# A change to a kernel

A Trainium2 kernel in raw Bass. Each change is traced through the code before it is run; then its result is given, and at the end why.

## The inputs

The reference program's inputs, by name, type and shape:

~~~text
x: float32 [64, 128, 512]
ctx_2048: float32 [64, 128, 512]
mask_BxS2_bk0: bool [64, 128]
L0_ffn_G: float32 [512, 8]
L0_ffn_gate_w: float32 [8, 64, 512]
L0_ffn_up_w: float32 [8, 64, 512]
L0_ffn_down_w: float32 [8, 512, 64]
L0_ffn_lora_A: float32 [8, 16, 512]
L0_ffn_lora_B: float32 [8, 512, 16]
~~~

## The kernel

This version passes the check below. Parts that the changes do not touch are left out, as marked.

~~~python
from contextlib import ExitStack
import numpy as np
import concourse.bass as bass
from concourse import mybir
F32 = mybir.dt.float32
F32R = mybir.dt.float32r
BF16 = mybir.dt.bfloat16
I32 = mybir.dt.int32
U32 = mybir.dt.uint32
U8 = mybir.dt.uint8
ALU = mybir.AluOpType
ACT = mybir.ActivationFunctionType
AX = mybir.AxisListType
B, S, D = 64, 128, 512
P = 128
KD = D // P
E, FE, R = 8, 64, 16
TOK = B * S
EPS = 1e-5
BIG = 1e30
SCALE = 1.0 / np.sqrt(float(D))
TB = 4
NB = B // TB
# ... lines 24 to 29 left out
XW, SHIFT, RSTD, W1, ROW1, W2, ROW2, TOKEN = 520, 512, 513, 514, 515, 516, 517, 518
ZW = D + XW
NQ = TOK // P + EP - 1
GU = 2 * FE + R
WE = KD * GU
# ... lines 35 to 46 left out
GP = 32
# ... lines 48 to 55 left out
RX, RC, RE = 11, 6, 16
assert RC % 2 == 0
CG, CT = D, D + E
CW = CT + KD * (S + E)
RO, RS = 9, 12
RI = RO + RS
IDENT, BEFORE, BASE, ROW0, LAST0, IOTA, NEXT, PART, SIGN, LOW, IDS, STRIPS, PACK = np.cumsum(
    [0, P, P, 2 * E, 2 * E, 2 * E, E, SEG, 1, 1, 1, TB, 2 * E]).tolist()
NCONST = PACK + len(GROUPS)
def xattn_moe(nc, x, cc, mask, wg, dn, g, consts, out):
    with ExitStack() as stack:
# ... lines 67 to 74 left out
        bank0, bank1, bank2, bank3 = (bank(f"bank{i}") for i in range(4))
        rd_ps = [stack.enter_context(nc.psum_tensor(f"rd{i}", [P, 1024], F32)) for i in range(2)]
        RD, RG = 256, 768
        xT_ps, sc_ps, pT_ps, rt_ps = bank0, bank1, bank2, bank3
        GMEAN, TABLES, OVER, PROD, STRIP = 128, (64, 256), 448, 0, 128
# ... lines 80 to 84 left out
        g_sb, g_mean = sb("g_sb", [KD, E]), sb("g_mean", [E])
        g_strip, g_parts = sb("g_strip", [KD, GP]), sb("g_parts", [S])
        const_sb = sb("const_sb", [NCONST])
        ident = const_sb[:, IDENT:IDENT + P]
        before, after, ones, tile_of = sb("before", [P], BF16), sb("after", [P], BF16), sb("ones", [P], BF16), sb("tile_of", [B], BF16)
        base = sb("base", [2 * E], BF16)
        nhalf = sb("nhalf", [2, TB])
        pad, zeros = sb("pad", [ZW]), sb("zeros", [S])
        t1 = sb("t1", [2, KG])
        z_own = sb("z_own", [RO, ZW])
        hT = sb("hT", [2, KD, P])
# ... lines 96 to 99 left out
        counts, filled, n_blocks = sb("counts", [2, E], I32), sb("filled", [2, E], I32), sb("n_blocks", [2, E], I32)
        left_i, total127, filled128 = sb("left_i", [2, E], I32), sb("total127", [2, E]), sb("filled128", [2, E])
# ... lines 102 to 105 left out
        lanes, skip = sb("lanes", [2, COVER - KA], BF16), sb("skip", [2, COVER - KA], I32)
        expert, table, first_row = sb("expert", [2]), sb("table", [4]), sb("first_row", [2, NQ], I32)
        packed = sb("packed", [2, len(GROUPS)], I32)
        with ExitStack() as sweep:
            dn_hi = sb_of(sweep, "dn_hi", [2, D])
            x_sb = sb_of(sweep, "x_sb", [RX, D + E])
            cc_sb = sb_of(sweep, "cc_sb", [RC, CW])
            mask_sb, any_sb = sb_of(sweep, "mask_sb", [S], U8), sb_of(sweep, "any_sb", [1])
            bias, valid = sb_of(sweep, "bias", [S + E], BF16), sb_of(sweep, "valid", [B])
# ... lines 115 to 118 left out
            std1 = sb_of(sweep, "std1", [2, TB])
            xn, xnT = sb_of(sweep, "xn", [2, D]), sb_of(sweep, "xnT", [2, KD, P])
            masked, rowmin = sb_of(sweep, "masked", [2, S]), sb_of(sweep, "rowmin", [2, 1])
            prob, rowsum, rinv = sb_of(sweep, "prob", [2, S]), sb_of(sweep, "rowsum", [2, 1]), sb_of(sweep, "rinv", [2, 1])
            pT = sb_of(sweep, "pT", [2, S])
            xe = sb_of(sweep, "xe", [RE, XW])
# ... lines 125 to 135 left out
        x_loaded = [sem(f"x_loaded{i}") for i in range(RX)]
# ... lines 137 to 143 left out
        xT_done, xnT_ready, scores_done = map(sem, ("xT_done", "xnT_ready", "scores_done"))
        any_ready, valid_done, valid_ready, bias_ready = map(sem, ("any_ready", "valid_done", "valid_ready", "bias_ready"))
        masked_ready, prob_ready, rinv_ready = map(sem, ("masked_ready", "prob_ready", "rinv_ready"))
        pT_done, pT_ready, readout_done, x1_ready = map(sem, ("pT_done", "pT_ready", "readout_done", "x1_ready"))
        avg_set, mean_done, mean_ready, g_centred = map(sem, ("avg_set", "mean_done", "mean_ready", "g_centred"))
        strips_done, strips_ready, prod_done, prod_ready, part_ready = map(
            sem, ("strips_done", "strips_ready", "prod_done", "prod_ready", "part_ready"))
# ... lines 151 to 153 left out
        lsum_ready, linv_ready, count_done, place_ready, row_ready, token_ready, weight_ready = map(
            sem, ("lsum_ready", "linv_ready", "count_done", "place_ready", "row_ready", "token_ready", "weight_ready"))
        x1_scattered = [sem(f"x1_scattered{i}") for i in range(RE // TB)]
        total_done, tab_set, tab_step, table_ready, tabT_done, tabT_ready = map(
            sem, ("total_done", "tab_set", "tab_step", "table_ready", "tabT_done", "tabT_ready"))
        over_step, lanes_done, skip_ready = sem("over_step"), sem("lanes_done"), sem("skip_ready")
        padded = [sem(f"padded{k}") for k in range(2)]
        row_loaded = [sem(f"row_loaded{i}") for i in range(RI)]
        row_left = [sem(f"row_left{i}") for i in range(RI)]
        h_ready, hT_done, hT_ready, gu_done, th_ready, t1_ready, gg_ready, ggT_done, hi_ready, lo_ready, again, y_done, z_ready = map(
# ... lines 164 to 169 stand in the diff
            return 16 * (q // ring)
        def all_left(n, slot, ring):
            return 16 * len(range(slot, n, ring))
        early = [(0, 1), (1, 2), (2, TB), (TB, TB + 2), (TB + 2, 2 * TB)]
        def early_group(n):
            return next(i for i, (lo, hi) in enumerate(early) if n < hi)
        def read_ahead(t):
            return {0: [], 1: [4, 5], 2: [6, 7], 3: [8, 9]}.get(t, [t + 6] if t + 6 < B else [])
        def in_sweep(t, stage):
            return 0 <= t - stage < B
# ... lines 180 to 187 left out
        def _(sp):
            def load_x(n):
                if n >= RX:
                    sp.wait_ge(x1_ready, n - RX + 1)
                sp.dma_start(x_sb[:, n % RX, 0:D], x[n]).then_inc(x_loaded[n % RX], 16)
# ... lines 193 to 213 left out
            for n in range(5, B):
# ... lines 215 to 221 left out
                if n % 6 == 4 and (n - 10) // 6 in range(E):
# ... lines 223 to 225 left out
                    sp.dma_start(x1_rows[at:at + P, :], pad[:, D:ZW]).then_inc(padded[0], 16)
# ... lines 227 to 229 left out
            def load_block(q):
                k, at = divmod(q, NQ)
# ... lines 232 to 234 left out
                if k == 0:
                    sp.dma_start(rows_of(q)[:, D:ZW], x1_rows[bass.ds(first, P), :]).then_inc(row_loaded[q % RI], 16)
                else:
                    sp.dma_start(rows_of(q), z_rows[bass.ds(first, P), :]).then_inc(row_loaded[q % RI], 16)
            def scattered(batches):
                for i in range(RE // TB):
                    sp.wait_ge(x1_scattered[i], all_left(batches, i, RE // TB) * TB)
# ... lines 242 to 247 left out
            for q in range(2 * NQ):
# ... lines 249 to 253 left out
                if q == KA:
                    sp.wait_ge(tabT_ready, 2)
                    scattered(NB)
# ... lines 257 to 264 left out
        def _(pe):
            def turn_x(n):
                pe.wait_ge(xn_ready, n + 1)
                if n >= 1:
                    pe.wait_ge(xnT_ready, n)
                for k in range(KD):
                    mm = pe.transpose(xT_ps[:, k * P:(k + 1) * P], xn[:, n % 2, k * P:(k + 1) * P], ident)
                mm.then_inc(xT_done, 1)
            def by_feature(n, k, width):
                at = CT + k * (S + E)
                return cc_sb[:, n % RC, at:at + width]
# ... lines 276 to 292 stand in the diff
                    pe.wait_ge(cc_loaded[n % RC], 16 * (n // RC + 1))
                if i == 0:
                    pe.wait_ge(g_centred, 2)
                else:
                    pe.wait_ge(x1_ready, 2 * i - 1)
                for k in range(0, KD, 2):
                    for j in range(4):
                        mm = pe.matmul(rd_ps[0][j * GP:(j + 1) * GP, STRIP:STRIP + S], g_strip[:, k + j % 2, :], by_feature(2 * i + j // 2, k + j % 2, S),
                                       start=(k == 0), stop=(k == KD - 2))
                mm.then_inc(strips_done, 1)
            def context_by_g(i):
                pe.wait_ge(strips_ready, i + 1)
                pe.matmul(rd_ps[0][:, PROD:PROD + 2 * E], g_parts[:], const_sb[:, STRIPS:STRIPS + 2 * E], start=True, stop=True).then_inc(prod_done, 1)
            def mean_g():
                pe.wait_ge(avg_set, 1)
                pe.wait_ge(g_loaded, 16)
                for k in range(KD):
                    mm = pe.matmul(pT_ps[:, GMEAN:GMEAN + E], avg, g_sb[:, k, :], start=(k == 0), stop=(k == KD - 1))
                mm.then_inc(mean_done, 1)
            def turn_prob(n):
# ... lines 313 to 315 left out
                pe.transpose(pT_ps[:, 0:S], prob[:, n % 2, :], ident).then_inc(pT_done, 1)
# ... lines 317 to 323 left out
            def add_rest(m):
# ... lines 325 to 328 left out
                mm = pe.matmul(counted, after[:], chosen, start=False, stop=False, skip_group_check=True)
                for ahead in range(1, TB):
                    mm = pe.matmul(counted[:, 0:(TB - ahead) * 2 * E], ones[:], chosen[:, ahead * 2 * E:], start=False, stop=(ahead == TB - 1), skip_group_check=True)
                return mm
            def rank(m):
                counted, chosen = rt_ps[:, 0:TB * 2 * E], hot[:, m % 2, :, :].rearrange("p b f -> p (b f)")
                pe.wait_ge(hot_ready, m + 1)
                if m == 0:
                    pe.wait_ge(before_ready, 3)
                    pe.matmul(counted, ones[:], base[:].rearrange("p (b f) -> p b f", b=1).broadcast_to([P, TB, 2 * E]), start=True, stop=False, skip_group_check=True)
# ... lines 339 to 344 left out
                mm = pe.matmul(counted, before[:], chosen, start=False, stop=False, skip_group_check=True)
                for back in range(1, TB):
                    mm = pe.matmul(counted[:, back * 2 * E:], ones[:], chosen[:, 0:(TB - back) * 2 * E], start=False, stop=(back == TB - 1), skip_group_check=True)
                mm.then_inc(count_done, 1)
            def total(m):
                add_rest(m - 1).then_inc(total_done, 1)
            def turn_table(i):
                (lo, hi), (first, last) = blocks_of(i), groups_of(i)
                pe.wait_ge(table_ready, 2 * i + 2)
                for k in range(4):
                    what = const_sb[:, PACK + first:PACK + last] if k < 2 else ident[:, lo:hi]
                    at = TABLES[i] + (k * (last - first) if k < 2 else 2 * (last - first) + (k - 2) * (hi - lo))
                    mm = pe.matmul(rt_ps[:, at:at + what.shape[1]], table[:, k:k + 1].broadcast_to([P, P]), what, start=False, stop=True, skip_group_check=True)
                mm.then_inc(tabT_done, 1)
# ... lines 359 to 365 left out
            pe.matmul(rt_ps[:, 0:B], any_sb[0:B, :].broadcast_to([B, P]), ident[0:B, 0:B], start=True, stop=True).then_inc(valid_done, 1)
            warm_up(WARM[1])
            for t in range(SWEEP):
                if in_sweep(t, 1):
# ... lines 370 to 374 left out
                if in_sweep(t, 2) and t % 2 == 0:
                    context_by_g((t - 2) // 2)
                if in_sweep(t, 0):
                    turn_x(t)
                if in_sweep(t, 2):
                    readout(t - 2)
                if in_sweep(t, 1) and t % 2 == 1:
                    strips_by_g((t - 1) // 2)
                if in_sweep(t, 7) and (t - 7) % TB == 0:
# ... lines 384 to 389 left out
            def turn_h(q):
# ... lines 391 to 396 left out
                for k in range(KD):
                    mm = pe.transpose(hT_ps[q % 2][:, k * P:(k + 1) * P], rows_of(q)[:, k * P:(k + 1) * P], ident)
                mm.then_inc(hT_done, 1)
            word = {}
            def expert_at(q):
                k, at = divmod(q, NQ)
# ... lines 403 to 410 left out
            def gate_up(q, at):
# ... lines 412 to 414 left out
                for k in range(KD):
                    mm = pe.matmul(gu_ps[q % 2][:, 0:GU], hT[:, q % 2, k, :], wg_flat[:, bass.ds(at + k * GU, GU)], start=(k == 0), stop=(k == KD - 1))
                mm.then_inc(gu_done, 1)
# ... lines 418 to 422 left out
            def down(q, at):
# ... lines 424 to 428 left out
                pe.matmul(y_ps[j][:], ggT_a[:, j, :], a_flat[:, bass.ds(at, D)], start=True, stop=False)
                pe.matmul(y_ps[j][:], ggT_b[:, j, :], b_flat[:, bass.ds(at, D)], start=False, stop=True).then_inc(y_done, 1)
# ... lines 431 to 433 left out
            for t in range(TICKS):
                turn, into, gated, back = (in_tick(t, i) for i in range(4))
                if t == 1:
                    pe.wait_ge(part_ready, B)
# ... lines 438 to 451 left out
                if t == RANKED:
                    rank(NB - 1)
                if t == SHARED:
                    total(NB)
# ... lines 456 to 462 left out
        def _(act):
            def keep_xT(n):
                act.wait_ge(xT_done, n + 1)
                if n >= 2:
                    act.wait_ge(scores_done, n - 1)
                act.copy(xnT[:, n % 2, :, :], xT_ps[:].rearrange("p (k s) -> p k s", k=KD)).then_inc(xnT_ready, 1)
            def keep_pT(n):
# ... lines 470 to 472 left out
                act.activation(pT[:, n % 2, :], pT_ps[:, 0:S], ACT.Copy, scale=valid[:, n:n + 1]).then_inc(pT_ready, 1)
            def keep_strips(i):
# ... lines 475 to 477 left out
                act.copy(g_parts[:], rd_ps[0][:, STRIP:STRIP + S]).then_inc(strips_ready, 1)
# ... lines 479 to 482 left out
            def normalise_x(n):
                m, b = divmod(n, TB)
# ... lines 485 to 490 left out
                act.activation(xn[:, n % 2, :], x_sb[:, n % RX, 0:D], ACT.Identity, scale=norm[:, m % 2, 0, b, 1:2],
                               bias=norm[:, m % 2, 0, b, 0:1]).then_inc(xn_ready, 1)
            def down_hi(i):
# ... lines 494 to 496 left out
                act.activation(dn_hi[:, i % 2, :].bitcast(F32R), dn_part(i).bitcast(F32), ACT.Copy, scale=const_sb[:, SIGN:SIGN + 1]).then_inc(dn_hi_ready, 1)
            def down_left(i):
                act.wait_ge(dn_hi_ready, i + 1)
                act.activation(dn_part(i).bitcast(F32), dn_part(i).bitcast(F32), ACT.Copy, scale=const_sb[:, LOW:LOW + 1]).then_inc(dn_low_left, 1)
            def softmax_exp(n):
                act.wait_ge(masked_ready, n + 1)
                if n >= 2:
                    act.wait_ge(pT_done, n - 1)
# ... lines 505 to 510 stand in the diff
                act.activation(lexp[:], lexp[:], ACT.Exp).then_inc(lexp_ready, 1)
            act.dma_start(mask_sb[0:B, :], mask).then_inc(mask_loaded, 16)
            act.dma_start(const_sb[:], consts).then_inc(const_loaded, 16)
            act.dma_start(g_sb[:], g).then_inc(g_loaded, 16)
            act.wait_ge(const_loaded, 16)
            act.copy(tile_of[:], ident[:, 0:B]).then_inc(before_ready, 1)
            act.copy(before[:], const_sb[:, BEFORE:BEFORE + P]).then_inc(before_ready, 1)
            act.copy(base[:], const_sb[:, BASE:BASE + 2 * E]).then_inc(before_ready, 1)
            normalise_x(0)
            act.wait_ge(valid_done, 1)
            act.copy(valid[:], rt_ps[:, 0:B]).then_inc(valid_ready, 1)
            act.wait_ge(valid_ready, 1)
            for t in range(SWEEP):
                if in_sweep(t, 2) and t % 2 == 0:
                    keep_strips((t - 2) // 2)
                if in_sweep(t, 2):
                    keep_pT(t - 2)
                if in_sweep(t, 2) and t % 2 == 0:
                    keep_prod((t - 2) // 2)
                if t + 2 in SUMS_AT:
                    down_hi(SUMS_AT.index(t + 2))
                if t in SUMS_AT:
                    down_left(SUMS_AT.index(t))
                if in_sweep(t, 0):
                    keep_xT(t)
                if in_sweep(t, 1):
# ... lines 537 to 542 stand in the diff
                row = rows_of(q)
                act.wait_ge(row_loaded[q % RI], 16 * (q // RI + 1))
                act.activation(row[:, 0:D], row[:, D:2 * D], ACT.Identity, scale=row[:, D + RSTD:D + RSTD + 1],
                               bias=row[:, D + SHIFT:D + SHIFT + 1]).then_inc(h_ready, 1)
            def keep_hT(q):
                act.wait_ge(hT_done, q + 1)
                if q >= 2:
                    act.wait_ge(gu_done, q - 1)
                act.copy(hT[:, q % 2, :, :], hT_ps[q % 2][:].rearrange("p (k s) -> p k s", k=KD)).then_inc(hT_ready, 1)
            def half_tanh(q):
# ... lines 553 to 555 left out
                act.activation(th[:, q % 2, :], gu_ps[q % 2][:, 0:FE], ACT.Tanh, scale=0.5).then_inc(th_ready, 1)
# ... lines 557 to 563 left out
            for t in range(TICKS):
# ... lines 565 to 573 left out
                if t == SHARED - 1:
                    router_exp(NB - 1)
        @block.vector
        def _(dve):
            def early_stats(n):
                dve.wait_ge(x_loaded[n % RX], 16 * (n // RX + 1))
                if n >= 2:
                    dve.wait_ge(mv1_ready, n - 1)
                dve.bn_stats(st1[:, n % 2, :], x_sb[:, n % RX, 0:D]).then_inc(st1_done, 1)
# ... lines 583 to 585 left out
            def stats_x(n):
                m, b = divmod(n, TB)
                dve.wait_ge(x_loaded[n % RX], 16 * (n // RX + 1))
                if m >= 4 and b == 0:
                    dve.wait_ge(moment, MOMENTS * (m - 3))
                dve.bn_stats(stats[:, (m - 1) % 2, 0, b, :], x_sb[:, n % RX, 0:D]).then_inc(x_stats, 1)
            def kinds(j):
                return slice(0 if j + 1 < NB else 1, 2)
            def moment_sums(j):
                of = stats[:, j % 2, kinds(j), :, :]
                if j + 1 < NB:
# ... lines 597 to 600 left out
                else:
                    dve.wait_ge(norm_step, 3 * (j - 1))
                    dve.wait_ge(x_norm_ready, 2 * min(j - 1, NB - 2))
                dve.tensor_tensor(apart[:, kinds(j), :], of[:, :, :, 1], of[:, :, :, 4], ALU.subtract).then_inc(moment, 1)
                dve.tensor_tensor(means[:, kinds(j), :], of[:, :, :, 1], of[:, :, :, 4], ALU.add).then_inc(moment, 1)
                dve.tensor_tensor(sums[:, kinds(j), :], of[:, :, :, 2], of[:, :, :, 5], ALU.add).then_inc(moment, 1)
            def moment_square(j):
                dve.wait_ge(moment, MOMENTS * (j - 1) + 1)
                dve.scalar_tensor_tensor(out=apart[:, kinds(j), :], in0=apart[:, kinds(j), :], scalar=D / 4.0, in1=apart[:, kinds(j), :],
                                         op0=ALU.mult, op1=ALU.mult).then_inc(moment, 1)
            def moment_add(j):
                dve.wait_ge(moment, MOMENTS * (j - 1) + 4)
                dve.tensor_tensor(sums[:, kinds(j), :], sums[:, kinds(j), :], apart[:, kinds(j), :], ALU.add).then_inc(moment, 1)
            def moment_var(j):
                dve.wait_ge(moment, MOMENTS * (j - 1) + 5)
                dve.tensor_scalar(var[:, kinds(j), :], sums[:, kinds(j), :], 1.0 / D, EPS, ALU.mult, ALU.add).then_inc(moment, 1)
            def x_norm(m):
                dve.wait_ge(x_scale_ready, m - 1)
                dve.wait_ge(moment, MOMENTS * (m - 1))
                dve.wait_ge(part_ready, TB * (m - 1))
                dve.scalar_tensor_tensor(out=norm[:, m % 2, 0, :, 0], in0=means[:, 0, :], scalar=-0.5, in1=norm[:, m % 2, 0, :, 1],
                                         op0=ALU.mult, op1=ALU.mult).then_inc(x_norm_ready, 1)
                dve.tensor_tensor(std1[:, m % 2, :], var[:, 0, :], norm[:, m % 2, 0, :, 1], ALU.mult).then_inc(x_norm_ready, 1)
            def mask_rows():
                dve.wait_ge(mask_loaded, 16)
                dve.tensor_reduce(any_sb[0:B, :], mask_sb[0:B, :], AX.X, ALU.max).then_inc(any_ready, 1)
                dve.memset(bias[:], 0.0).then_inc(bias_ready, 1)
                dve.wait_ge(any_ready, 1)
                dve.wait_ge(bias_ready, 1)
                dve.tensor_scalar(bias[0:B, 0:S], mask_sb[0:B, :], any_sb[0:B, :], BIG, ALU.subtract, ALU.mult).then_inc(bias_ready, 1)
            def mask_scores(n):
# ... lines 632 to 642 stand in the diff
                    dve.wait_ge(x1_ready, n - 1)
                dve.reciprocal(rinv[:, n % 2, :], rowsum[:, n % 2, :]).then_inc(rinv_ready, 1)
            def add_readout(n):
                m, b = divmod(n, TB)
                dve.wait_ge(rinv_ready, n + 1)
                dve.wait_ge(readout_done, n + 1)
                if n >= RE and b == 0:
                    slots = RE // TB
                    dve.wait_ge(x1_scattered[m % slots], 16 * TB * (m // slots))
                dve.wait_ge(part_ready, n + 1)
                dve.scalar_tensor_tensor(out=xe[:, n % RE, 0:D + E], in0=rd_ps[n % 2][:, RD:RG + E], scalar=rinv[:, n % 2, :], in1=x_sb[:, n % RX, :],
                                         op0=ALU.mult, op1=ALU.add).then_inc(x1_ready, 1)
            def stats_x1(n):
                m, b = divmod(n, TB)
# ... lines 657 to 659 left out
                dve.bn_stats(stats[:, (m + 1) % 2, 1, b, :], xe[:, n % RE, 0:D]).then_inc(x1_stats, 1)
            def slots_of(m):
                at = TB * m % RE
                return slice(at, at + TB)
            def best(n):
                m, b = divmod(n, TB)
# ... lines 666 to 668 left out
                dve.max(top[:, m % 2, b, :], xe[:, n % RE, D:D + E]).then_inc(top_ready, 1)
            def which_best(n):
                m, b = divmod(n, TB)
# ... lines 672 to 674 left out
                dve.max_index(which[:, m % 2, b, :], top[:, m % 2, b, :], xe[:, n % RE, D:D + E]).then_inc(which_ready, 1)
# ... lines 676 to 684 left out
            def choose_hot(m):
# ... lines 686 to 688 left out
                dve.tensor_tensor(hot[:, m % 2, :, :].rearrange("p b (k e) -> p b k e", k=2),
                                  pair[:].rearrange("p b (k o) -> p b k o", o=1).broadcast_to([P, TB, 2, E]),
                                  const_sb[:, IOTA:IOTA + E].rearrange("p (b k e) -> p b k e", b=1, k=1).broadcast_to([P, TB, 2, E]),
                                  ALU.is_equal).then_inc(hot_ready, 1)
            def locate_place(m):
# ... lines 694 to 698 left out
                dve.tensor_tensor(place[:].rearrange("p b k e -> p (b k e)"), counted, hot[:, m % 2, :, :].rearrange("p b f -> p (b f)"),
                                  ALU.mult).then_inc(place_ready, 1)
            def locate_row(m):
                dve.wait_ge(place_ready, m + 1)
                with nc.allow_low_precision(reason="one row number and zeros, exact in float32"):
                    dve.tensor_reduce(xe[:, slots_of(m), ROW1:ROW2 + 1:2].bitcast(I32), place[:], AX.X, ALU.add).then_inc(row_ready, 1)
            def weigh_sum(m):
                dve.wait_ge(lexp_ready, m + 1)
                dve.tensor_reduce(lsum[:], lexp[:, :, 0:E], AX.X, ALU.add).then_inc(lsum_ready, 1)
            def weigh_inverse(m):
                dve.wait_ge(lsum_ready, m + 1)
                dve.reciprocal(linv[:], lsum[:]).then_inc(linv_ready, 1)
            def weigh_row(m):
                own = slots_of(m)
                dve.wait_ge(linv_ready, m + 1)
# ... lines 714 to 721 stand in the diff
                dve.wait_ge(mean_ready, 1)
                dve.tensor_tensor(g_strip[:, :, 0:E], g_sb[:], g_mean[:].rearrange("p (k e) -> p k e", k=1).broadcast_to([P, KD, E]), ALU.subtract).then_inc(g_centred, 1)
            EARLY = 4
            q_here = const_sb[:, PART:PART + 1]
            def per_pass(at, n):
                return const_sb[:, at:at + 2 * n].rearrange("p (k e) -> p k e", k=2)
            def tally():
                return rt_ps[:, 0:2 * E].rearrange("p (k e) -> p k e", k=2)
            def early_counts():
# ... lines 731 to 736 left out
            def early_scan():
                dve.wait_ge(tab_step, 2)
                dve.tensor_scalar(scan[0][:, :, Z:Z + E], filled[:], 1.0, None, ALU.mult).then_inc(tab_step, 1)
                dve.tensor_scalar(filled128[:], filled[:], -float(P), None, ALU.mult).then_inc(tab_step, 1)
# ... lines 741 to 743 left out
            def late_left():
                dve.wait_ge(tab_step, 17)
                dve.tensor_tensor(left_i[:], total127[:], filled128[:], ALU.add).then_inc(tab_step, 1)
# ... lines 747 to 749 left out
            def late_count():
                dve.wait_ge(tab_step, 19)
                dve.tensor_scalar(n_left[:], n_blocks[:], 1.0, None, ALU.mult).then_inc(tab_step, 1)
            def late_sums():
                dve.wait_ge(tab_step, 39)
                dve.tensor_reduce(expert[:], picked[:], AX.X, ALU.add).then_inc(tab_step, 1)
                dve.tensor_reduce(jumps[:], jump[:], AX.X, ALU.add).then_inc(tab_step, 1)
            def overlap_sums():
                dve.wait_ge(over_step, 4)
                dve.tensor_reduce(over[:], jump[:], AX.X, ALU.add).then_inc(over_step, 1)
            def sum_step(done, i, n):
                have, to, step = scan[i % 2], scan[1 - i % 2], 1 << i
                dve.wait_ge(tab_step, done + i)
                dve.tensor_tensor(to[:, :, Z:Z + n], have[:, :, Z:Z + n], have[:, :, Z - step:Z - step + n], ALU.add).then_inc(tab_step, 1)
            def place_blocks(done, n):
                dve.wait_ge(tab_step, done)
                dve.tensor_scalar(past[:, :, 0:n], scan[1][:, :, Z:Z + n], q_here, None, ALU.is_le).then_inc(tab_step, 1)
                dve.tensor_scalar(row_at[:, :, 0:n + 1], scan[1][:, :, Z - 1:Z + n], q_here, -float(P), ALU.subtract, ALU.mult).then_inc(tab_step, 1)
            def place_starts(done, n):
                dve.wait_ge(tab_step, done + 2)
                dve.tensor_tensor(row_at[:, :, 0:n + 1], row_at[:, :, 0:n + 1], starts[:, :, 0:n + 1], ALU.add).then_inc(tab_step, 1)
            def jump_blocks(done, n):
                dve.wait_ge(tab_step, done)
                dve.tensor_tensor(jump[:, :, 0:n], row_at[:, :, 1:n + 1], row_at[:, :, 0:n], ALU.subtract).then_inc(tab_step, 1)
                dve.tensor_tensor(picked[:, :, 0:n], past[:, :, 0:n],
                                  const_sb[:, NEXT:NEXT + n].rearrange("p (k e) -> p k e", k=1).broadcast_to([P, 2, n]), ALU.mult).then_inc(tab_step, 1)
            def jump_past(done, n):
                dve.wait_ge(tab_step, done + 2)
                dve.tensor_tensor(jump[:, :, 0:n], jump[:, :, 0:n], past[:, :, 0:n], ALU.mult).then_inc(tab_step, 1)
                dve.tensor_reduce(expert[:], picked[:, :, 0:n], AX.X, ALU.add).then_inc(tab_step, 1)
            def jump_sums(done, n):
                dve.wait_ge(tab_step, done + 4)
                dve.tensor_reduce(jumps[:], jump[:, :, 0:n], AX.X, ALU.add).then_inc(tab_step, 1)
            def set_table(done):
                dve.wait_ge(tab_step, done)
                dve.tensor_tensor(jumps[:], jumps[:], row_at[:, :, 0], ALU.add).then_inc(tab_step, 1)
                dve.tensor_scalar(table[:, 0:2], expert[:], 1.0, None, ALU.mult).then_inc(table_ready, 1)
            def set_rows(done):
                dve.wait_ge(tab_step, done + 1)
                dve.tensor_scalar(table[:, 2:4], jumps[:], float(NOWHERE), None, ALU.min).then_inc(table_ready, 1)
            def keep_skip():
                dve.wait_ge(lanes_done, 1)
                dve.tensor_scalar(skip[:].rearrange("p k q -> p (k q)"), rt_ps[:, OVER:OVER + 2 * (COVER - KA)], q_here, float(ROWS),
                                  ALU.is_gt, ALU.mult).then_inc(skip_ready, 1)
# ... lines 794 to 800 left out
            dve.memset(zeros[:], 0.0)
# ... lines 802 to 804 left out
            dve.memset(starts[:], float(NOWHERE)).then_inc(tab_set, 1)
            dve.memset(bounds[:], 0.0).then_inc(tab_set, 1)
            early_stats(0)
            early_mean(0)
            early_stats(1)
            early_mean(1)
            mask_rows()
            for n in (2, 3):
                early_stats(n)
                early_mean(n)
# ... lines 815 to 821 stand in the diff
                if in_sweep(t, 3):
                    which_best(t - 3)
                if j is not None:
                    moment_sums(j)
                if in_sweep(t, 2):
                    row_weights(t - 2)
                if j is not None:
                    moment_square(j)
                if in_sweep(t, 6) and (t - 6) % TB == 0:
                    choose_pair((t - 6) // TB)
                if j is not None:
                    moment_add(j)
                if in_sweep(t, 8) and (t - 8) % TB == 0:
# ... lines 835 to 841 stand in the diff
                    early_counts()
                if t == TALLY + 2:
                    sum_step(EARLY, 0, E)
                if t == TALLY + 3:
                    place_blocks(EARLY + 3, E)
                if t == TALLY + 4:
                    jump_past(EARLY + 6, E)
                if t == TALLY + 5:
                    set_rows(EARLY + 11)
                if in_sweep(t, 6) and (t - 6) % TB == 0:
# ... lines 852 to 854 left out
                if in_sweep(t, 8) and (t - 8) % TB == 0:
                    locate_row((t - 8) // TB)
                if in_sweep(t, 9) and (t - 9) % TB == 0:
# ... lines 858 to 874 left out
                if in_sweep(t, 2):
# ... lines 876 to 894 left out
                if in_sweep(t, 2):
                    best(t - 2)
                if t % TB == 2 and t // TB + 1 in range(2, NB):
                    x_norm(t // TB + 1)
                if in_sweep(t, 8) and (t - 8) % TB == 0:
# ... lines 900 to 904 left out
            choose_pair(NB - 1)
            moment_sums(NB)
            choose_hot(NB - 1)
            moment_square(NB)
            moment_add(NB)
            moment_var(NB)
# ... lines 911 to 914 left out
            def gated(q):
# ... lines 916 to 919 left out
                dve.scalar_tensor_tensor(out=halves(t1[:, j, :])[:, 0:3:2, :], in0=halves(th[:, j, :]), scalar=1.0, in1=halves(gu_ps[j][:, 0:FE]),
                                         op0=ALU.add, op1=ALU.mult).then_inc(t1_ready, 1)
# ... lines 922 to 924 left out
                dve.tensor_tensor(gg[:, j, :].rearrange("p (i c) -> p i c", i=2), t1[:, j, :].rearrange("p (i c) -> p i c", i=2),
                                  twice(gu_ps[j][:, FE:GU]), ALU.mult).then_inc(gg_ready, 1)
# ... lines 927 to 934 left out
            def add_expert(q):
                (k, at), row = divmod(q, NQ), rows_of(q)
                weight, to = D + (W1, W2)[k], D + (ROW2, TOKEN)[k]
                dve.wait_ge(y_done, q + 1)
                if KA <= at < COVER:
                    dve.wait_ge(skip_ready, 1)
                    place_at = row[:, to:to + 1].bitcast(I32)
                    dve.tensor_tensor(place_at, place_at, skip[:, k, at - KA:at - KA + 1], ALU.add)
                dve.scalar_tensor_tensor(out=row[:, D:2 * D], in0=y_ps[q % 2][:], scalar=row[:, weight:weight + 1], in1=row[:, D:2 * D],
                                         op0=ALU.mult, op1=ALU.add).then_inc(z_ready, 1)
            dve.memset(t1[:, :, Q:2 * Q], 2.0)
            for t in range(TICKS):
                into, part, back = (in_tick(t, i) for i in (1, 2, 3))
                if into is not None:
                    gated(into)
                if part is not None:
                    gated_lo(part)
                    gated_again(part)
                if back is not None:
                    add_expert(back)
                if t == RANKED + 1:
                    locate_place(NB - 1)
# ... lines 957 to 963 stand in the diff
                    late_counts()
                if t == COUNTED + 1:
                    late_left()
                if t == COUNTED + 2:
                    late_blocks()
                if t == COUNTED + 3:
                    late_count()
                if t == SUMMED:
                    late_sums()
# ... lines 973 to 979 left out
        def _(pool):
            def early_norms(i):
                lo, hi = early[i]
                m, b, done = lo // TB, slice(lo % TB, lo % TB + hi - lo), 5 * i
# ... lines 984 to 986 left out
                pool.tensor_scalar(var[:, 0, b], mv[:, m, b, 1], EPS, None, ALU.add).then_inc(early_step, 1)
                pool.tensor_scalar(neg[:, 0, b], mv[:, m, b, 0], -1.0, None, ALU.mult).then_inc(early_step, 1)
# ... lines 989 to 991 left out
                pool.tensor_tensor(norm[:, m, 0, b, 0], neg[:, 0, b], norm[:, m, 0, b, 1], ALU.mult).then_inc(early_step, 1)
                pool.tensor_tensor(std1[:, m, b], var[:, 0, b], norm[:, m, 0, b, 1], ALU.mult).then_inc(early_step, 1)
# ... lines 994 to 996 left out
                pool.tensor_tensor(norm[:, m % 2, 0, :, 1], var[:, 0, :], nhalf[:, 0, :], ALU.pow).then_inc(x_scale_ready, 1)
            def norms(m):
                own = slice(TB * m % RE, TB * m % RE + TB)
                pool.wait_ge(moment, MOMENTS * (m + 1))
                pool.wait_ge(which_ready, TB * m + TB)
                if m >= 1:
                    pool.wait_ge(norm_step, 3 * m)
                pool.tensor_scalar(neg[:, 1, :], means[:, 1, :], -0.5, None, ALU.mult).then_inc(norm_step, 1)
# ... lines 1005 to 1010 stand in the diff
                pool.wait_ge(norm_step, 3 * m + 3)
                if m >= 1:
                    pool.wait_ge(weight_ready, m)
                pool.tensor_tensor(lexp[:, :, 0:E], mine, mine[:, :, 0:1].broadcast_to([P, TB, E]), ALU.subtract).then_inc(gap_step, 1)
                pool.wait_ge(gap_step, 2 * m + 1)
                pool.tensor_tensor(lexp[:, :, 0:E], lexp[:, :, 0:E], xe[:, own, RSTD:RSTD + 1].broadcast_to([P, TB, E]), ALU.mult).then_inc(gap_step, 1)
            def rows_at(row, at):
                return bass.IndirectOffsetOnAxis(ap=row[:, at:at + 1].bitcast(I32), axis=0)
            def turn_gaps(m):
                pool.wait_ge(gap_step, 2 * m + 2)
                pool.wait_ge(pair_ready, m + 1)
                pool.tensor_tensor(lexp[:, :, E], lexp[:, :, 1], turned[:], ALU.mult).then_inc(turn_step, 1)
                pool.wait_ge(turn_step, 2 * m + 1)
                pool.tensor_tensor(lexp[:, :, E + 1], lexp[:, :, 1], lexp[:, :, E], ALU.subtract).then_inc(turn_step, 1)
            def scatter_x1(n):
                m, row = n // TB, xe[:, n % RE, :]
                pool.wait_ge(row_ready, m + 1)
                pool.wait_ge(norm_step, 3 * m + 3)
                pool.wait_ge(token_ready, m + 1)
                pool.wait_ge(weight_ready, m + 1)
                pool.indirect_dma_start(out=x1_rows[:, :], out_offset=rows_at(row, ROW1), in_=row, in_offset=None,
                                        bounds_check=ROWS - 1, oob_is_err=False).then_inc(x1_scattered[m % (RE // TB)], 16)
            def down_parts(i):
                pool.wait_ge(dn_low_left, i + 1)
                pool.tensor_tensor(dn_part(i), dn_part(i).bitcast(F32), dn_hi[:, i % 2, :], ALU.add).then_inc(dn_ready, 1)
            def scatter_block(q):
                row = rows_of(q)
                pool.wait_ge(z_ready, q + 1)
                if q < NQ:
                    pool.indirect_dma_start(out=z_rows[:, :], out_offset=rows_at(row, D + ROW2), in_=row, in_offset=None,
                                            bounds_check=ROWS - 1, oob_is_err=False).then_inc(row_left[q % RI], 16)
                else:
                    pool.indirect_dma_start(out=out[:, :], out_offset=rows_at(row, D + TOKEN), in_=row[:, D:2 * D], in_offset=None,
                                            bounds_check=TOK - 1, oob_is_err=False).then_inc(row_left[q % RI], 16)
            one, two, others = (slice(Z + i * E, Z + (i + 1) * E) for i in range(3))
            q_here, last_rows, first_rows = const_sb[:, PART:PART + 1], *(
                const_sb[:, at:at + 2 * E].rearrange("p (k e) -> p k e", k=2) for at in (LAST0, ROW0))
            def late_one():
                pool.wait_ge(tab_step, 20)
                pool.tensor_scalar(scan[0][:, :, one], filled128[:], -1.0 / P, None, ALU.mult).then_inc(tab_step, 1)
            def late_two():
                pool.wait_ge(tab_step, 21)
                pool.tensor_scalar(scan[0][:, :, two], n_left[:], 2.0, None, ALU.min).then_inc(tab_step, 1)
                pool.tensor_scalar(starts[:, :, 2 * E:SEG], n_left[:], -float(P), None, ALU.mult).then_inc(tab_step, 1)
            def late_others():
                pool.wait_ge(tab_step, 23)
                pool.tensor_tensor(scan[0][:, :, others], n_left[:], scan[0][:, :, two], ALU.subtract).then_inc(tab_step, 1)
                pool.tensor_tensor(starts[:, :, E:2 * E], starts[:, :, 2 * E:SEG], total127[:], ALU.add).then_inc(tab_step, 1)
            def late_starts():
                pool.wait_ge(tab_step, 25)
                pool.tensor_tensor(starts[:, :, E:2 * E], starts[:, :, E:2 * E], last_rows, ALU.add).then_inc(tab_step, 1)
                pool.tensor_scalar(starts[:, :, 2 * E:SEG], scan[0][:, :, two], float(P), None, ALU.mult).then_inc(tab_step, 1)
            def late_thirds():
                pool.wait_ge(tab_step, 27)
                pool.tensor_tensor(starts[:, :, 2 * E:SEG], starts[:, :, 2 * E:SEG], starts[:, :, E:2 * E], ALU.add).then_inc(tab_step, 1)
            def late_scan(i):
                have, to, step = scan[i % 2], scan[1 - i % 2], 1 << i
                pool.wait_ge(tab_step, 28 + i)
                pool.tensor_tensor(to[:, :, Z:Z + SEG], have[:, :, Z:Z + SEG], have[:, :, Z - step:Z - step + SEG], ALU.add).then_inc(tab_step, 1)
            def late_past():
                pool.wait_ge(tab_step, 33)
                pool.tensor_scalar(past[:], scan[1][:, :, Z:Z + SEG], q_here, None, ALU.is_le).then_inc(tab_step, 1)
                pool.tensor_scalar(row_at[:], scan[1][:, :, Z - 1:Z + SEG], q_here, -float(P), ALU.subtract, ALU.mult).then_inc(tab_step, 1)
            def late_rows():
                pool.wait_ge(tab_step, 35)
                pool.tensor_tensor(row_at[:], row_at[:], starts[:], ALU.add).then_inc(tab_step, 1)
                pool.tensor_tensor(picked[:], past[:], const_sb[:, NEXT:NEXT + SEG].rearrange("p (k e) -> p k e", k=1).broadcast_to([P, 2, SEG]),
                                   ALU.mult).then_inc(tab_step, 1)
            def late_jump():
# ... lines 1080 to 1082 left out
                pool.tensor_tensor(jump[:], jump[:], past[:], ALU.mult).then_inc(tab_step, 1)
            def late_table():
                pool.wait_ge(tab_step, 41)
                pool.tensor_tensor(jumps[:], jumps[:], row_at[:, :, 0], ALU.add).then_inc(tab_step, 1)
                pool.tensor_scalar(table[:, 0:2], expert[:], 1.0, None, ALU.mult).then_inc(table_ready, 1)
                pool.wait_ge(tab_step, 42)
                pool.tensor_scalar(table[:, 2:4], jumps[:], float(NOWHERE), None, ALU.min).then_inc(table_ready, 1)
# ... lines 1090 to 1092 left out
            def overlap_jump():
# ... lines 1094 to 1096 left out
                pool.tensor_tensor(jump[:], jump[:], past[:], ALU.mult).then_inc(over_step, 1)
            def overlap_rows():
# ... lines 1099 to 1102 left out
                pool.tensor_scalar(over[:], over[:], 0.0, float(P), ALU.max, ALU.min).then_inc(over_step, 1)
            def overlap_lanes():
                pool.wait_ge(over_step, 7)
                for k in range(2):
                    pool.tensor_scalar(lanes[:, k, :], ident[:, KA:COVER], over[:, k:k + 1], None, ALU.mult).then_inc(over_step, 1)
            pool.memset(ones[:], 1.0).then_inc(ones_set, 1)
            pool.memset(nhalf[:], -0.5).then_inc(set_up, 1)
            pool.memset(avg, 1.0 / D).then_inc(avg_set, 1)
            pool.memset(pad[:], 0.0).then_inc(pad_set, 1)
            pool.wait_ge(set_up, 1)
            for i in range(len(early)):
                early_norms(i)
            pool.wait_ge(pad_set, 1)
            pool.wait_ge(const_loaded, 16)
            pool.tensor_scalar(after[:], const_sb[:, BEFORE:BEFORE + P], -1.0, 1.0, ALU.mult, ALU.add).then_inc(after_set, 1)
            pool.tensor_scalar(pad[:, D + ROW2:D + TOKEN + 1].bitcast(I32), const_sb[:, PART:PART + 1].broadcast_to([P, 2]), float(ROWS), None, ALU.add).then_inc(pad_set, 1)
            for t in range(SWEEP):
# ... lines 1120 to 1125 stand in the diff
                    norms((t - 6) // TB)
                if in_sweep(t, 7) and (t - 7) % TB == 0:
                    gaps((t - 7) // TB)
                    turn_gaps((t - 7) // TB)
                if t in SUMS_AT:
                    down_parts(SUMS_AT.index(t))
# ... lines 1132 to 1137 stand in the diff
                scatter_block(q)
                if q % 3 == 2 and q // 3 in range(TB):
                    scatter_x1(B - TB + q // 3)
                if q == COUNTED + 1:
                    late_one()
                    late_two()
                if q == COUNTED + 2:
                    late_others()
                if q == COUNTED + 3:
# ... lines 1147 to 1172 left out
def kernel(x, ctx_2048, mask_BxS2_bk0, L0_ffn_G, L0_ffn_gate_w, L0_ffn_up_w, L0_ffn_down_w, L0_ffn_lora_A, L0_ffn_lora_B):
# ... lines 1174 to 1177 left out
    g = np.asarray(L0_ffn_G).reshape(KD, P, E).transpose(1, 0, 2)
    by_feature = ctx.transpose(0, 2, 1).reshape(B, KD, P, S).transpose(0, 2, 1, 3)
    by_feature = np.concatenate([by_feature, np.broadcast_to(g, (B, P, KD, E))], 3).reshape(B, P, KD * (S + E))
    cc = np.concatenate([ctx, np.zeros((B, P, E), np.float32), by_feature], 2)
    gate, up, down, lora_a, lora_b = (np.asarray(w) for w in (L0_ffn_gate_w, L0_ffn_up_w, L0_ffn_down_w, L0_ffn_lora_A, L0_ffn_lora_B))
    into = np.concatenate([gate, up[:, :Q], lora_a, up[:, Q:]], 1)
    into = into.transpose(2, 0, 1).reshape(KD, P, E, GU).transpose(1, 2, 0, 3).reshape(P, E, KD * GU)
    down, lora_b = down.transpose(2, 0, 1), lora_b.transpose(2, 0, 1)
    back = np.stack([np.concatenate([down[:Q], lora_b, lora_b, down[Q:], again], 0) for again in (down[:Q], down[Q:])], 1)
    consts = np.zeros((P, NCONST), np.float32)
# ... lines 1188 to 1201 left out
    consts[:, IDS:IDS + TB] = np.arange(P)[:, None] + P * np.arange(TB)
# ... lines 1203 to 1209 left out
    args.append(nc.dram_tensor("out_x", (TOK, D), F32, kind="ExternalOutput").ap())
    xattn_moe(nc, *args)
    return run_bass_kernel_spmd(nc, [arrays], core_ids=[0]).results[0]["out_x"].reshape(B, S, D)
~~~

## The check

Each version is built for the chip and then run in the instruction-level simulator with its race detector on. The run must end, and the outputs must be finite and agree with the reference within bounds. A version can fail by a data race, a semaphore race, a deadlock, NaN or inf, wrong values, a read of memory that it has not written, or a refusal by the build. The simulator fills memory that was never written with NaN and refuses most reads of bytes that still belong to an earlier tile.

## Change 1, to the kernel above

~~~diff
--- before.py
+++ after.py
@@ -164,6 +164,8 @@
             sem, ("h_ready", "hT_done", "hT_ready", "gu_done", "th_ready", "t1_ready", "gg_ready", "ggT_done", "hi_ready", "lo_ready",
                   "again", "y_done", "z_ready"))
         MOMENTS = 6
+        def scores_of(n):
+            return sc_ps[:, n % 2 * 256:n % 2 * 256 + 256]
         def dn_part(i):
             return (dn_a, dn_b)[i % 2][:, i // 2, 0:D]
         def left(q, ring):
@@ -276,17 +278,17 @@
             def scores(n):
                 pe.wait_ge(xnT_ready, n + 1)
                 pe.wait_ge(cc_loaded[n % RC], 16 * (n // RC + 1))
-                if n >= 1:
-                    pe.wait_ge(masked_ready, n)
-                    pe.wait_ge(part_ready, n)
-                else:
+                if n >= 2:
+                    pe.wait_ge(masked_ready, n - 1)
+                    pe.wait_ge(part_ready, n - 1)
+                if n == 0:
                     pe.wait_ge(bias_ready, 2)
                     pe.wait_ge(before_ready, 1)
-                pe.matmul(sc_ps[:, 0:S + E], tile_of[:, n:n + 1].broadcast_to([P, S]), bias[:], start=True, stop=False)
+                pe.matmul(scores_of(n)[:, 0:S + E], tile_of[:, n:n + 1].broadcast_to([P, S]), bias[:], start=True, stop=False)
                 for k in range(KD):
                     if k == KD // 2 and n >= 1:
                         turn_prob(n - 1)
-                    mm = pe.matmul(sc_ps[:, 0:S + E], xnT[:, n % 2, k, :], by_feature(n, k, S + E), start=False, stop=(k == KD - 1))
+                    mm = pe.matmul(scores_of(n)[:, 0:S + E], xnT[:, n % 2, k, :], by_feature(n, k, S + E), start=False, stop=(k == KD - 1))
                 mm.then_inc(scores_done, 1)
             def strips_by_g(i):
                 for n in (2 * i, 2 * i + 1):
@@ -505,6 +507,10 @@
                     act.wait_ge(rinv_ready, n - 1)
                 act.activation(prob[:, n % 2, :], masked[:, n % 2, :], ACT.Exp, scale=-1.0, bias=rowmin[:, n % 2, :],
                                accum_out=rowsum[:, n % 2, :]).then_inc(prob_ready, 1)
+            def keep_part(n):
+                m, b = divmod(n, TB)
+                act.wait_ge(scores_done, n + 1)
+                act.activation(x_sb[:, n % RX, D:D + E], scores_of(n)[:, S:S + E], ACT.Copy, scale=std1[:, m % 2, b:b + 1]).then_inc(part_ready, 1)
             def router_exp(m):
                 act.wait_ge(gap_step, 2 * m + 2)
                 act.wait_ge(turn_step, 2 * m + 2)
@@ -537,6 +543,8 @@
                     softmax_exp(t - 1)
                 if in_sweep(t, -1):
                     normalise_x(t + 1)
+                if in_sweep(t, 1):
+                    keep_part(t - 1)
                 if in_sweep(t, 8) and (t - 8) % TB == 0:
                     router_exp((t - 8) // TB)
             def normalise(q):
@@ -632,11 +640,8 @@
                 dve.wait_ge(scores_done, n + 1)
                 if n >= 2:
                     dve.wait_ge(prob_ready, n - 1)
-                dve.tensor_tensor_reduce(masked[:, n % 2, :], sc_ps[:, 0:S], zeros[:], -SCALE, 3e38, ALU.add, ALU.min,
+                dve.tensor_tensor_reduce(masked[:, n % 2, :], scores_of(n)[:, 0:S], zeros[:], -SCALE, 3e38, ALU.add, ALU.min,
                                          rowmin[:, n % 2, :]).then_inc(masked_ready, 1)
-            def keep_part(n):
-                m, b = divmod(n, TB)
-                dve.tensor_scalar(x_sb[:, n % RX, D:D + E], sc_ps[:, S:S + E], std1[:, m % 2, b:b + 1], None, ALU.mult).then_inc(part_ready, 1)
             def row_weights(n):
                 dve.wait_ge(prob_ready, n + 1)
                 if n >= 2:
@@ -714,8 +719,6 @@
                 dve.scalar_tensor_tensor(out=xe[:, own, W1:W2 + 1:2], in0=lexp[:, :, E:E + 2], scalar=0.5,
                                          in1=linv[:].rearrange("p (b o) -> p b o", o=1).broadcast_to([P, TB, 2]),
                                          op0=ALU.mult, op1=ALU.mult).then_inc(weight_ready, 1)
-            def number(m):
-                dve.tensor_scalar(xe[:, slots_of(m), TOKEN].bitcast(I32), const_sb[:, IDS:IDS + TB], float(TB * P * m), None, ALU.add).then_inc(token_ready, 1)
             def centre_g():
                 dve.wait_ge(mean_done, 1)
                 dve.tensor_copy(g_mean[:], pT_ps[:, GMEAN:GMEAN + E]).then_inc(mean_ready, 1)
@@ -815,7 +818,6 @@
             for t in range(SWEEP):
                 if in_sweep(t, 1):
                     mask_scores(t - 1)
-                    keep_part(t - 1)
                 j = t // TB if t % TB == 2 and t // TB in range(1, NB) else None
                 if j is not None:
                     stats_x1(t - 3)
@@ -835,7 +837,6 @@
                     locate_place((t - 8) // TB)
                 if in_sweep(t, 9) and (t - 9) % TB == 0:
                     weigh_inverse((t - 9) // TB)
-                    number((t - 9) // TB)
                 if in_sweep(t, 3) and j is None:
                     stats_x1(t - 3)
                 if t == TALLY + 1:
@@ -957,7 +958,6 @@
                     locate_row(NB - 1)
                 if t == SHARED:
                     weigh_sum(NB - 1)
-                    number(NB - 1)
                     weigh_inverse(NB - 1)
                     weigh_row(NB - 1)
                 if t == COUNTED:
@@ -1005,6 +1005,9 @@
                 pool.tensor_tensor(xe[:, own, RSTD], var[:, 1, :], nhalf[:, 1, :], ALU.pow).then_inc(norm_step, 1)
                 pool.wait_ge(norm_step, 3 * m + 2)
                 pool.tensor_tensor(xe[:, own, SHIFT], neg[:, 1, :], xe[:, own, RSTD], ALU.mult).then_inc(norm_step, 1)
+            def number(m):
+                own = slice(TB * m % RE, TB * m % RE + TB)
+                pool.tensor_scalar(xe[:, own, TOKEN].bitcast(I32), const_sb[:, IDS:IDS + TB], float(TB * P * m), None, ALU.add).then_inc(token_ready, 1)
             def gaps(m):
                 mine = top[:, m % 2, :, :]
                 own = slice(TB * m % RE, TB * m % RE + TB)
@@ -1120,6 +1123,8 @@
                 if in_sweep(t, 10):
                     pool.wait_ge(x1_ready, min(t - 2, B))
                     scatter_x1(t - 10)
+                if in_sweep(t, 9) and (t - 9) % TB == 0:
+                    number((t - 9) // TB)
                 if t % TB == 2 and t // TB + 1 in range(2, NB):
                     x_scale(t // TB + 1)
                 if in_sweep(t, 6) and (t - 6) % TB == 0:
@@ -1132,6 +1137,7 @@
             for n in range(SWEEP - 10, B - TB):
                 scatter_x1(n)
             norms(NB - 1)
+            number(NB - 1)
             gaps(NB - 1)
             turn_gaps(NB - 1)
             for q in range(2 * NQ):
~~~

### Trace

1. The diff, in its order.
 - `scores_of(n)` is added: 256 columns of `sc_ps` (bank1) at offset 0 for even n and 256 for odd n.
 - `scores`: its reuse waits become `masked_ready` and `part_ready` at n - 1 for n >= 2, and both matmuls write `scores_of(n)[:, 0:S + E]`.
 - ACT gains `keep_part`: it reads columns 128:136 of the half and `std1`, writes `x_sb[..., D:D + E]` and increments `part_ready`.
 - The ACT loop calls it after `normalise_x(t + 1)`.
 - `mask_scores` reads the half, and DVE's `keep_part` and its call go.
 - DVE's `number` and its two calls go.
 - Pool gains `number`, writing `xe[:, own, TOKEN]` and incrementing `token_ready`, with calls at t = 4m + 9 and after `norms(NB - 1)`.

2. Geometry of the halves. `xT_ps, sc_ps, pT_ps, rt_ps = bank0, bank1, bank2, bank3` makes `sc_ps` a single bank, and the name `xT_ps`, used for 4 x 128 fp32 columns, gives a 512-column bank. Even n writes columns 0:136 and odd n writes 256:392, bytes 0:544 and 1024:1568. The bytes are disjoint and in range, but both halves lie in one 2 KiB bank across all four quadrants.

3. Does `start=True` for n + 1 damage the sums for n? The Trainium skill's PSUM page says a first matmul clears the written-bits of the whole bank and leaves the data. Group n has already issued its `stop`, and matmuls complete in program order, so no open group is cut. The finished values stay.

4. Is a half overwritten while being read? `scores(2)` waits `masked_ready` 1 and `part_ready` 1, so both readers of n = 0 are done. `scores(33)` waits 32 of each, which covers n = 31, the last user of its half. `scores(63)` waits 62 of each and covers n = 61. Byte reuse is ordered.

5. Is the bank itself ordered between PE and its readers? At n = 1 there is no reuse wait, only `xnT_ready` 2 and `cc_loaded`. `xnT_ready` 2 comes from `keep_xT(1)` in ACT's trip t = 1, which stands before `softmax_exp(0)` in that trip. Its wait `xT_done` 2 comes from `turn_x(1)`, which needs `xn_ready` 2 and `xnT_ready` 1. None of these requires `masked_ready` 1. Meanwhile DVE's `mask_scores(0)` waits `scores_done` 1 and reads `scores_of(0)`. So the bias matmul of `scores(1)` into 256:392 can run during DVE's read of 0:128.

6. A middle trip, n = 20. `scores(20)` asks for `masked_ready` 19 and `part_ready` 19, which cover items up to 18. `mask_scores(19)` produces `masked_ready` 20 and is not covered. Other printed PE waits nearby: `strips_by_g` waits `x1_ready, 2 * i - 1`; its call in PE trip t = 19 (i = 9) asks for 17, which is `add_readout(16)`. `keep_xT(20)` waits `scores_done` 19. None of these reaches `mask_scores(19)`. The removed `masked_ready, n` and `part_ready, n` were the lines that covered it.

7. The ACT reader meets the same bank. Within `scores(n + 1)`, `turn_prob(n)` sits before k = 2. If it waits for the probabilities (its wait lines are left out), PE resumes k = 2 and 3 once `softmax_exp(n)` is done. ACT's `keep_part(n)` comes after that in the same trip, behind only `normalise_x(n + 2)`, and reads bank1 at `scores_of(n)`. `scores(n + 1)` waits only for `part_ready` n, which is `keep_part(n - 1)`. Here too no printed wait separates a PE write from an ACT read.

8. Could disjoint columns excuse this? The Trainium skill's PSUM page says two engines on the same bank and quadrant collide whichever columns they use, and that guarding must be by bank and quadrant. Here all 128 partitions, so all quadrants, are shared. The kernel's own `strips_by_g` fits that rule: it writes `rd_ps[0]` columns 128:256, disjoint from the readout at `RD` = 256, yet waits for `x1_ready, 2 * i - 1`, the end of the even readout's read. The two halves of bank1 have no such line.

9. ACT against DVE reads of one item: `keep_part(n)` follows `softmax_exp(n)`, which waits `masked_ready, n + 1`. That read pair is ordered. `mask_scores(n + 1)` against `keep_part(n)` is looser: it needs `scores_done` n + 2, which the printed waits do not tie to `keep_part(n)`, so a second, read-read overlap in bank1 is possible.

10. Operands of the moved `keep_part`. ACT may read PSUM, and a pointer scale with `ACT.Copy` has the form used in `keep_pT`. `std1` is protected against rewriting by `x_norm`'s `part_ready, TB * (m - 1)`: for m = 2 it asks for 4, the four users of slot 0. That `std1` is written before the read hangs on waits of `normalise_x` that are left out. The destination feeds `add_readout`, which waits `part_ready, n + 1`.

11. Does the move deadlock? `add_readout(n)` in DVE trip n + 2 needs ACT's trip n + 1; `scores(n)` needs `keep_part(n - 2)` from ACT's trip n - 1. `x_norm(2)` in trip 6 needs `keep_part(3)` from trip 4. Each points to an earlier trip, so the printed lines form no cycle.

12. `number` on Pool. `xe` column 518 lies inside `0:D + E` = 0:520, so the logits must have been consumed first. `norms(m)` at t = 4m + 6 earlier on Pool waits `which_ready, TB * m + TB`, which covers them. For slot reuse at m = 4, t = 25, the scatter branch of that trip waits `x1_ready` 23, past `add_readout(16)`, itself behind `x1_scattered`. `scatter_x1(4m)` comes at 4m + 10, after the call, and waits `token_ready`. The final call follows `norms(15)`. SBUF operands are legal on Pool, and `const_loaded` was waited.

13. Weighing. Byte reuse, the token move and slot order hold. The unguarded bank1 access appears from n = 1 and recurs for each item: PE writes one half while DVE or ACT may read the other. Waits of omitted lines could narrow the overlap, but the changed `scores` waits allow it on the printed lines. The forecast is a PSUM bank conflict reported as a data race.

Verdict before the run: it fails with a data race (chance of passing: 10 in 100).

### Result

The version failed with a data race.

~~~text
PsumBankConflict: PSUM bank conflict (core 0): PE WRITE(bank1) and the earlier Activation READ(bank1) both use PSUM bank 1, partitions 0-31, and nothing orders them: the earlier instruction is Activation instruction #14 and engine PE is only synchronized with Activation instructions through #11.
Prior Instruction I-12110 : ACT Activation wait:S[scores_done]>=1 out=[dt.float32@x_sb_set+512:[[5720, 128], [1, 8]]] in=[dt.float32@bank1_set+128:[[512, 128], [1, 8]], 0, dt.float32@std1_set:[[8, 128], [1, 1]], 0] func=ActivationFunctionType.Copy  update:S[part_ready]++1
Current Instruction I-2589 :  PE Matmult wait:S[cc_loaded1]>=16 out=[dt.float32@bank1_set+256:[[512, 128], [1, 136]]] in=[dt.bfloat16@bias_set:[[136, 128], [1, 136]], dt.bfloat16@tile_of_set+1:[[64, 128], [0, 128]]] start_tensor_calc=True stop_tensor_calc=False tile_size=(128, 128) tile_position=(0, 0) 
~~~

## Trying a fix

Steps 5 and 7 found it: I-2589 is the bias matmul of `scores(1)`, Activation #14 is `keep_part(0)`, and PE knows only #11. Eight banks are taken, so halves cannot separate; `scores(n)` must wait `part_ready` n, plus `masked_ready` n for DVE's read.

~~~diff
--- before.py
+++ after.py
@@ -279,8 +279,8 @@
                 pe.wait_ge(xnT_ready, n + 1)
                 pe.wait_ge(cc_loaded[n % RC], 16 * (n // RC + 1))
-                if n >= 2:
-                    pe.wait_ge(masked_ready, n - 1)
-                    pe.wait_ge(part_ready, n - 1)
-                if n == 0:
+                if n >= 1:
+                    pe.wait_ge(masked_ready, n)
+                    pe.wait_ge(part_ready, n)
+                else:
                     pe.wait_ge(bias_ready, 2)
                     pe.wait_ge(before_ready, 1)
~~~

Both readers of item n - 1 now finish before PE touches bank1 for item n, which also separates `mask_scores(n)` from `keep_part(n - 1)`. The halves and both moves stay. The new edge from `keep_part(n - 1)` follows `softmax_exp(n - 1)` and `normalise_x(n + 1)`; no printed line makes these need `scores(n)`, so a deadlock is unlikely. The remaining risk is `std1` on ACT or `number` on Pool, where some waits are left out. Chance of passing: 86 in 100.

The patched version passed the check.

The run confirms that the two restored waits close the reported race without a deadlock; the patched version was not run on a chip. It cures the fault and keeps both moves, but gives up overlapping `scores(n)` with item n - 1's readers, so the halves of `scores_of` no longer serve that. "plus `masked_ready` n" adds no order: `part_ready` n follows `softmax_exp(n - 1)`, which waits `masked_ready` n.

## Why change 1 failed

The rule comes from the Trainium skill's PSUM page: two engines may not use one bank and 32-partition quadrant at once, whichever columns they touch. Before the change both readers of item n - 1 were on DVE, and `masked_ready, n` with `part_ready, n` held the next write back until they were done.

A chip would be harmed where the accesses overlap: the page records `PSUM_COLLISION` and wrong read data, disjoint columns included.

The trace in hindsight. Steps 5 and 7, under the rule in step 8, decided it. Step 5 found the write with DVE as reader; step 7 found the ACT reader that the message names.

The first run settles the write against the ACT read. The DVE pair of step 5 and the read-read pair of step 9 were not reported. The patched version has neither: `scores(n)` waits for both readers of item n - 1, and `mask_scores(n)` waits for `scores_done` n + 1, which comes after that.

Step 7's resumption at k = 2 rests on left-out `turn_prob` waits, step 10's `std1` order on left-out lines of `normalise_x`, and step 11's trip for `add_readout` on a left-out call. Step 5 also passed over `strips_by_g(0)`, which waits `g_centred, 2` in PE trip t = 1; whether that orders `scores(1)` behind `mask_scores(0)` depends on the left-out call of `centre_g`, so its DVE pair at n = 1 is not certain.

To carry over. When a PSUM buffer is split into halves so that reuse waits can be loosened by one item, check that the halves lie in different banks (or quadrants), and order any two engines' accesses to one bank and quadrant, two reads included.
